# A change to a kernel

A Trainium2 kernel in raw Bass. Each change is traced through the code before it is run; then its result is given, and at the end why.

## The inputs

From the reference program:

~~~python
kernel_name = 'mk_gps_d2_gnn_r64_843e61'
~~~

The reference program's inputs, by name, type and shape:

~~~text
x: float32 [128, 768]
src: int32 [2048]
dst: int32 [2048]
L0_gnn_W1: float32 [768, 6144]
L0_gnn_a_src1: float32 [8, 768]
L0_gnn_a_dst1: float32 [8, 768]
L0_gnn_b1: float32 [6144]
L0_gnn_W2: float32 [6144, 768]
L0_gnn_a_src2: float32 [1, 768]
L0_gnn_a_dst2: float32 [1, 768]
L0_gnn_b2: float32 [768]
L0_mix_Wqkv: float32 [2304, 768]
L0_mix_Wp: float32 [768, 768]
L0_mix_bp: float32 [768]
L0_mix_w_q: float32 [12, 64]
L0_mix_w_k: float32 [12, 64]
L0_ffn_w_router: float32 [8, 768]
L0_ffn_expert_bias: float32 [8]
L0_ffn_Wg: float32 [8, 1536, 768]
L0_ffn_Wu: float32 [8, 1536, 768]
L0_ffn_Wd: float32 [8, 768, 1536]
L0_ffn_sg: float32 [1536, 768]
L0_ffn_su: float32 [1536, 768]
L0_ffn_sd: float32 [768, 1536]
L1_gnn_W1: float32 [768, 256]
L1_gnn_a_src1: float32 [4, 64]
L1_gnn_a_dst1: float32 [4, 64]
L1_gnn_b1: float32 [256]
L1_gnn_W2: float32 [256, 256]
L1_gnn_a_src2: float32 [1, 256]
L1_gnn_a_dst2: float32 [1, 256]
L1_gnn_b2: float32 [256]
L1_gnn_Wm1: float32 [256, 256]
L1_gnn_bm1: float32 [256]
L1_gnn_Wm2: float32 [256, 768]
L1_gnn_bm2: float32 [768]
L1_mix_w_qkv: float32 [768, 2304]
L1_mix_w_proj: float32 [768, 768]
L1_mix_b_proj: float32 [768]
L1_ffn_P: float32 [8, 768, 16]
L1_ffn_C: float32 [8, 64, 16]
L1_ffn_W1: float32 [8, 64, 16, 32]
L1_ffn_b1: float32 [8, 64, 32]
L1_ffn_W2: float32 [8, 64, 32, 16]
L1_ffn_b2: float32 [8, 64, 16]
L1_ffn_G1: float32 [128, 256]
L1_ffn_g1b: float32 [256]
L1_ffn_G2: float32 [256, 768]
L1_ffn_g2b: float32 [768]
~~~

## The kernel

This version passes the check below. Parts that the changes do not touch are left out, as marked.

~~~python
from contextlib import ExitStack
import concourse.bass as bass
from concourse import mybir
P = 128
N = 128
D = 768
KD = D // P
HALF = D // 2
SLOT = 3072
R = 6
S = 3
H0 = 8
FS = 27
FB = 512
QKV0 = 0
TAIL0 = 27
FFN0 = 32
L1 = FFN0 + 3 * FS
NCH = L1 + 12
F32 = mybir.dt.float32
F32R = mybir.dt.float32r
BF16 = mybir.dt.bfloat16
I32 = mybir.dt.int32
U32 = mybir.dt.uint32
ALU = mybir.AluOpType
ACT = mybir.ActivationFunctionType
AX = mybir.AxisListType.X
PC = {}
_at = 0
for _n, _w in (("a1T", 96), ("b1", P), ("wr", 48), ("ebias", 8), ("gb1", 2), ("gb2", 2), ("bm1", 2), ("fg1b", 2)):
    PC[_n] = (_at, _at + _w)
    _at += _w
NSMALL = _at
FP, FB2, FCST = 2048, 2048 + D, 2048 + D + P
FCC, FG1 = 2048, 2560
FW2, FG2 = (2048, 0), 1024
PR0 = 1536
EPS = 1e-5
UNITS = 32
BIG = -1e30
SPREAD = (5, 4, 7)
WHOLE = 3 * D
HALVED = (0, 1, 2, 3, 5, 7)
LO_HALVED = HALVED + (FFN0, FFN0 + 1)
BLOCK = [(j, P * i) for j, n in enumerate((4, 2, 4, 2, 4)) for i in range(n)] + [(1, 0), (1, P)]
def chunk_len(c):
    if c in (4, 6, 8, 30, L1, L1 + 5):
        return 1536
    if c == L1 + 6:
        return FCST + 1
    if c == NCH - 1:
        return 2560
    return SLOT
def landed_at(c):
    return 16 * (c // R + 1)
def build(nc, x_d, src_d, dst_d, stream_d, small_d, wqb_d, wk_d, rows_d, ga_d, brow_d, wsm_d, w13_d, out_d):
    with ExitStack() as ctx:
        def sb(name, shape, dt=F32):
            return ctx.enter_context(nc.sbuf_tensor(name, shape, dt))
        def sem(name):
            return ctx.enter_context(nc.semaphore(name))
        ps = ctx.enter_context(nc.psum_tensor("ps", [P, 8, 512], F32))
        raw = sb("raw", [P, R, SLOT])
        whi = sb("whi", [P, S, SLOT], F32R)
        wlo = sb("wlo", [P, S, SLOT], F32R)
# ... lines 66 to 69 left out
        xres = sb("xres", [P, D])
# ... lines 71 to 75 left out
        iota = sb("iota", [P, P])
# ... lines 77 to 79 left out
        stat = sb("stat", [P, 160])
# ... lines 81 to 88 left out
        gqm = sb("gqm", [P, D])
        def sm(name):
            a, b = PC[name]
            return small[:, a:b]
# ... lines 93 to 97 left out
        bst = stat[:, 24:36]
        mv = stat[:, 36:38]
        rstd = stat[:, 38:39]
        mhalf = stat[:, 39:51]
        comb = stat[:, 51:78]
        veps = stat[:, 78:79]
        mixa = stat[:, 80:92]
        mst = stat[:, 92:96]
        edg = stat[:, 96:128]
        awt = sb("awt", [12, P])
        wkb = gz[:, 384:384 + D]
        zt1, ATs, dg = gz[:, 0:P], gz[:, P:2 * P], gz[:, 2 * P:3 * P]
        hsf = hsb[:].rearrange("p a n -> p (a n)")
        by_t = lambda t: t.bitcast(BF16).rearrange("p (n t) -> p n t", t=8)
        iota16, e16 = by_t(gqm[:, 0:512]), stat[:, 144:160].bitcast(BF16)
        soh = [by_t(hsf[:, 0:512]), by_t(hsf[:, 512:1024])]
        doh = [by_t(hsf[:, 1024:1536]), by_t(yb[:, 0:512])]
        asb = [hsf[:, 0:FB], hsf[:, FB:2 * FB]]
        hhb = [gz[:, 0:FB], gz[:, FB:2 * FB]]
        L1Z, L1D, L1AT = gz[:, 0:512], gz[:, 512:1024], gz[:, 1024:1536]
        gT, gT2 = yb[:, 0:256], yb[:, 256:512]
        fT = yb[:, 512:768]
        xTf = hTs
        a_rows = ((hTs[:], gqm[:]), (pa[:, 0:D], wkb))
        oT5 = qkv[:, D:D + P]
        yT, k2 = hsb[:, 0, :], hsb[:, 1, :]
        wsm = qkv[:, 0:1024]
        zz, zTs = hsb[:, 1, 0:512], gqm[:, 256:384]
        scs, se, ww = ps[:, 4, :], gz[:, 512:1024], gz[:, 1024:1536]
        def part_of(c, a, n):
            return raw[:, c % R, a:a + n]
# ... lines 129 to 136 left out
        w_ab = [whf[:, 2048 * p:2048 * (p + 1)] for p in range(4)]
        z_ab = whf[:, 8192:9216]
        wlf = wlo[:].rearrange("p s c -> p (s c)")
        expand, wTs = wlf[:, 0:2048], wlf[:, 2048:3072]
        tail_h, tail_l = (t[:].rearrange("p b n -> p (b n)")[:, 0:FB] for t in (xTh, xTl))
        cT, fold = eb[:, 0:256], eb[:, 512:576]
        tv, tden = gqm[:, 0:64], gqm[:, 64:72]
        t4 = gqm[:, 128:160]
        landed = [sem(f"landed{i}") for i in range(R)]
        hi_ready = sem("hi_ready")
        lo_ready = sem("lo_ready")
        used = sem("used")
        x_in = sem("x_in")
        first_in = {c: sem(f"first_in{c}") for c in HALVED}
        first_hi = sem("first_hi")
        first_lo = sem("first_lo")
        xf0_ready = sem("xf0_ready")
        cnt_ready = sem("cnt_ready")
        g_out = sem("g_out")
        al_ready = sem("al_ready")
        ffn_out = sem("ffn_out")
        tail_copied = sem("tail_copied")
        tail_ready = sem("tail_ready")
        edges_in = sem("edges_in")
        small_in = sem("small_in")
        wq_in = sem("wq_in")
        wk_in = sem("wk_in")
# ... lines 164 to 169 left out
        consts = sem("consts")
# ... lines 171 to 253 left out
        wcat_ready = sem("wcat_ready")
        wT_out = sem("wT_out")
        wT_copied = [sem("wT_first"), sem("wT_second")]
        c_copied = sem("c_copied")
        f_out = sem("f_out")
        f_gelu = sem("f_gelu")
        hid_out = sem("hid_out")
        gelu_done = sem("gelu_done")
        Y_out = sem("Y_out")
        spread_out = sem("spread_out")
        weighted = sem("weighted")
        def onehot_of(a):
            return (iota16, e16[:, a:a + 8].unsqueeze(1).broadcast_to([P, P, 8]))
        def wait(eng, s, v):
            if not (isinstance(v, int) and v <= 0):
                eng.wait_ge(s, v)
        class Chain:
            def __init__(self, eng, s):
                self.eng, self.s, self.base, self.k = eng, s, 0, 0
            def link(self, ins):
                self.k += 1
                ins.then_inc(self.s, 1)
                self.eng.wait_ge(self.s, self.base + self.k)
        block = ctx.enter_context(nc.Block())
        @block.sync
        def _(sp):
            def load(c, k, land_extra=0):
                n = chunk_len(k)
                sp.dma_start(raw[:, k % R, 0:n], stream_d[c, :, 0:n] if isinstance(c, int)
                             else stream_d[bass.ds(c, 1), :, 0:n].rearrange("a p n -> (a p) n")).then_inc(landed[k % R], 16)
            def load_halves(c):
                a = SLOT // 2
                sp.dma_start(raw[:, c % R, 0:a], stream_d[c, :, 0:a]).then_inc(first_in[c], 16)
                sp.dma_start(raw[:, c % R, a:SLOT], stream_d[c, :, a:SLOT]).then_inc(landed[c % R], 16)
            sp.dma_start(xres[:], x_d).then_inc(x_in, 16)
            load_halves(0)
            load_halves(1)
            sp.dma_start(edg[:, 0:16].bitcast(I32), src_d).then_inc(edges_in, 16)
            sp.dma_start(edg[:, 16:32].bitcast(I32), dst_d).then_inc(edges_in, 16)
            load_halves(2)
            sp.dma_start(pa[:, 0:D], wqb_d).then_inc(wq_in, 16)
            load_halves(3)
            load(4, 4)
            sp.dma_start(small[:], small_d).then_inc(small_in, 16)
            load_halves(5)
            sp.dma_start(wkb, wk_d).then_inc(wk_in, 16)
            sp.dma_start(brow[0:2, :], brow_d[0:2, :]).then_inc(brow_in, 16)
            sp.dma_start(brow[32:34, :], brow_d[2:4, :]).then_inc(brow_in, 16)
            sp.dma_start(brow[64:65, :], brow_d[4:5, :]).then_inc(brow_in, 16)
            def load_rows(h, p):
                at = h - 2 if isinstance(h, int) else bass.ds(h - 2, 1)
                for i in range(2):
                    row = rows_d[at, :, i * D:(i + 1) * D]
                    sp.dma_start(a_rows[p][i], row if isinstance(h, int) else row.rearrange("a p n -> (a p) n")).then_inc(row_in[p], 16)
            for c in range(R, 15):
                if c == 14:
                    sp.wait_ge(al_out, 2)
                    load_rows(2, 0)
                sp.wait_ge(lo_ready, c - R + 1)
                load_halves(c) if c in HALVED else load(c, c)
            with sp.Fori(3, H0 - 1, 2) as h:
                for k in range(R):
# ... lines 316 to 320 left out
                    else:
                        sp.wait_ge(lo_ready, 3 * h + (6 + k - R + 1))
                    load(c, 15 + k)
            for c in range(TAIL0, 34):
# ... lines 325 to 329 left out
                else:
                    sp.wait_ge(lo_ready, c - R + 1)
                load(c, c)
            with sp.Fori(34, L1 - 1, R) as c:
                for k in range(R):
                    sp.wait_ge(lo_ready, c + (k - R + 1))
                    load(c + k, 34 + k)
            for c in range(L1 - 1, L1 + 6):
                if c == L1:
                    sp.wait_ge(xn_ready, 4)
                    sp.dma_start(pa[:, 0:1024], ga_d).then_inc(ga_in, 16)
                    sp.dma_start(wsm, wsm_d).then_inc(wsm_in, 16)
                sp.wait_ge(lo_ready, c - R + 1)
                load(c, c)
            sp.wait_ge(gh_out, 1)
# ... lines 345 to 348 left out
            sp.wait_ge(mlp_out, 1)
            sp.dma_start(w1[3], w13_d).then_inc(w13_in, 16)
            for i, done in enumerate((16, 18)):
                sp.wait_ge(block_out, done)
                load(L1 + 10 + i, L1 + 10 + i)
            for half in range(2):
                sp.wait_ge(x_ready, 1 + half)
                sp.dma_start(out_d[:, half * HALF:(half + 1) * HALF], xres[:, half * HALF:(half + 1) * HALF]).then_inc(out_in, 16)
            sp.wait_ge(out_in, 32)
        @block.gpsimd
        def _(pool):
            ch = Chain(pool, pool_chain)
            nc.gpsimd.iota(iota[:], pattern=[[1, P]], base=0, channel_multiplier=0,
                           allow_small_or_imprecise_dtypes=True).then_inc(consts, 1)
            ch.link(nc.gpsimd.memset(ident[:], 0.0))
            nc.gpsimd.affine_select(out=ident[:], in_=ident[:], compare_op=ALU.not_equal, fill=1.0, base=0,
                                    pattern=[[-1, P]], channel_multiplier=1).then_inc(consts, 1)
            nc.gpsimd.memset(ones[:], 1.0).then_inc(consts, 1)
            ch.link(nc.gpsimd.memset(mhalf, -0.5))
            nc.gpsimd.memset(brow[96:97, :], 0.0).then_inc(consts, 1)
            def rsqrt(n):
                pool.wait_ge(ln_var, n)
                nc.gpsimd.tensor_tensor(rstd, veps, mhalf[:, 0:1], ALU.pow).then_inc(ln_rstd, 1)
            pool.wait_ge(consts, 4)
            rsqrt(1)
            rsqrt(2)
            rsqrt(3)
            pool.wait_ge(ffn_out, 2)
            nc.gpsimd.memset(z_ab.bitcast(F32), 0.0).then_inc(z_cleared, 1)
            for i in range(2):
                pool.wait_ge(squares, i + 1)
                nc.gpsimd.tensor_tensor(stat[:, 112 + 6 * i:118 + 6 * i], stat[:, 100 + 6 * i:106 + 6 * i], mhalf[:, 0:6],
                                        ALU.pow).then_inc(norms_ready, 1)
            rsqrt(4)
        @block.scalar
        def _(act):
            def hi(c, k, land, need=None, n=None):
                n = n or chunk_len(k)
                act.wait_ge(landed[k % R], land)
                need = c - S + 1 if need is None else need
                wait(act, used, need)
                nc.scalar.activation(whi[:, k % S, 0:n], raw[:, k % R, 0:n], ACT.Copy).then_inc(hi_ready, 1)
            def his(c):
                hi(c, c, landed_at(c))
            def copy(out, in_, s):
                nc.scalar.activation(out, in_, ACT.Copy).then_inc(s, 1)
            def xT_hi(n):
                for half in range(2):
                    act.wait_ge(xT_out, 2 * n - 1 + half)
                    copy(xTh[:, 3 * half:3 * half + 3, :].rearrange("p b n -> p (b n)"), ps[:, 2 + half, 0:HALF], xTh_ready)
            def xT_first(n):
                act.wait_ge(xT_out, 2 * n - 1)
                copy(xTf[:, 0:HALF], ps[:, 2, 0:HALF], xf_ready[0])
            def qkv_copy(i, bank):
                act.wait_ge(used, i + 1)
                n = 512 if i < 4 else 256
                copy(qkv[:, 512 * i:512 * i + n], ps[:, bank, 0:n], qkv_copied)
            def mix_softmax(n):
                act.wait_ge(mix_dve, n)
                nc.scalar.activation(awt[:], ps[0:12, 5, 128:256], ACT.Exp, bias=mst[0:12, 1:2], scale=0.125,
                                     accum_out=mst[0:12, 2:3]).then_inc(mix_act, 1)
            def h_copy(h, d, part, s, v):
                act.wait_ge(s, v)
                wait(act, agg_out, h - 1)
                n = 512 if part == 0 else 256
                copy(hsb[:, d, 512 * part:512 * part + n], ps[:, part, 0:n], h_copied)
            def soft_exp(n):
                act.wait_ge(score_ready, n)
                nc.scalar.activation(zt1, zt1, ACT.Exp, bias=nm[:, 0:1]).then_inc(exp_done, 1)
            def AT_copy(n):
                act.wait_ge(AT_out, n)
                copy(ATs, ps[:, 4, 128:256], AT_copied)
            def hT_copy(h):
                act.wait_ge(hT_out, h + 1)
                wait(act, al_out, h)
                copy(hTs[:, 0:512], ps[:, 7, :], hT_copied)
                copy(hTs[:, 512:768], ps[:, 4, 256:512], hT_copied)
            def elu_exp(n):
                act.wait_ge(agg_out, n)
                y = ps[:, 2:4, 0:HALF]
                wait(act, oTl_ready, n - 1)
                nc.scalar.activation(eb[:].rearrange("p (a n) -> p a n", a=2), y, ACT.Exp)
                nc.scalar.activation(yb[:].rearrange("p (a n) -> p a n", a=2), y, ACT.Relu).then_inc(y_ready, 1)
            def o_hi(n, free, s=used, split=True):
                act.wait_ge(elu_ready, n)
                wait(act, s, free)
                if not split:
                    nc.scalar.activation(oTh[:, 0:5 * P], yb[:, 0:5 * P], ACT.Copy, bias=-1.0)
                    nc.scalar.activation(oT5, yb[:, 5 * P:D], ACT.Copy, bias=-1.0).then_inc(oTh_ready, 1)
                else:
                    nc.scalar.activation(oTh[:], yb[:], ACT.Copy, bias=-1.0).then_inc(oTh_ready, 1)
            halves2 = (slice(0, SLOT // 2), slice(SLOT // 2, SLOT))
            def hi_half(c, half):
                if half:
                    act.wait_ge(landed[c % R], landed_at(c))
                else:
                    act.wait_ge(first_in[c], 16)
                    wait(act, used, c - S + 1)
                copy(whi[:, c % S, halves2[half]], raw[:, c % R, halves2[half]], hi_ready if half else first_hi)
            def hi_halves(c):
                hi_half(c, 0)
                hi_half(c, 1)
            hi_half(0, 0)
            xT_hi(1)
            hi_half(0, 1)
            hi_halves(1)
            hi_halves(2)
            qkv_copy(0, 0)
            hi_halves(3)
            qkv_copy(1, 1)
            his(4)
            qkv_copy(2, 2)
            hi_halves(5)
            qkv_copy(3, 3)
            mix_softmax(2)
            his(6)
            hi_half(7, 0)
            qkv_copy(4, 7)
            act.wait_ge(mix_pe, 2)
# ... lines 468 to 477 left out
            h_copy(1, 1, 0, used, 8)
            act.wait_ge(landed[10 % R], landed_at(10))
            nc.scalar.activation(whi[:, 10 % S, halves2[0]], raw[:, 10 % R, halves2[0]], ACT.Copy)
            soft_exp(1)
# ... lines 482 to 531 left out
            def silu(j, d, done):
                act.wait_ge(used, done)
                wait(act, hh_ready, j - 1)
                nc.scalar.activation(asb[d], ps[:, d, :], ACT.Silu).then_inc(silu_done, 1)
            def hT_hi(j, free):
                act.wait_ge(T_out, j + 1)
                act.wait_ge(used, free)
                copy(oTh[:, 0:FB], ps[:, 4, :], hTh_ready)
            silu(0, 0, 33)
            his(35)
            def fstep(j, c, d, k, land, last=False):
                hi(c + 2, k + 2, land(k + 2))
                silu(j, d, c + 1)
                hT_hi(j - 1, c)
                hi(c + 3, k + 3, land(k + 3))
                if not last:
                    hi(c + 4, k + 4, land(k + 4))
# ... lines 549 to 556 left out
            def relu2(out, col, name, s, n):
                act.wait_ge(s, n)
                for b in range(2):
                    nc.scalar.activation(out[:, b * P:(b + 1) * P], ps[:, 7, col + b * P:col + (b + 1) * P], ACT.Relu,
                                         bias=sm(name)[:, b:b + 1]).then_inc(relu_ready, 1)
            def q_square(bank, n, at, done):
                act.wait_ge(block_out, done)
                copy(yT[:, at:at + n], ps[:, bank, 0:n], q_copied)
                nc.scalar.activation(xn[:, at:at + n], ps[:, bank, 0:n], ACT.Square).then_inc(q_squared, 1)
            def k_square(bank, n, at, done):
                act.wait_ge(block_out, done)
                nc.scalar.activation(k2[:, at:at + n], ps[:, bank, 0:n], ACT.Square).then_inc(k_squared, 1)
            def w1_round(p):
                if p < 3:
                    act.wait_ge(landed[(L1 + 6 + p) % R], landed_at(L1 + 6 + p))
                else:
                    act.wait_ge(w13_in, 16)
                copy(w_ab[p], w1[p], w1_rounded)
# ... lines 575 to 618 left out
            def gelu(u, d):
                act.wait_ge(hid_out, u + 1)
                wait(act, Y_out, u - 3)
                nc.scalar.activation(hg[:, 512 * d:512 * d + 512], ps[:, d, :], ACT.Gelu_apprx_tanh).then_inc(gelu_done, 1)
# ... lines 623 to 637 left out
        def _(dve):
            ch = Chain(dve, dve_chain)
            link = ch.link
            V = nc.vector
            def lo(c, k, n=None):
                n = n or chunk_len(k)
                dve.wait_ge(hi_ready, c + 1)
                V.tensor_tensor(wlo[:, k % S, 0:n], raw[:, k % R, 0:n], whi[:, k % S, 0:n].bitcast(F32),
                                ALU.subtract).then_inc(lo_ready, 1)
            def los(c):
                lo(c, c)
            def add_half(half, bank):
                a = slice(half * HALF, (half + 1) * HALF)
                link(V.tensor_tensor(xres[:, a], ps[:, bank, 0:HALF], xres[:, a], ALU.add))
            def stats_half(half):
                return V.bn_stats(bst[:, 6 * half:6 * half + 6], xres[:, half * HALF:(half + 1) * HALF])
            def residual(b0, s, v):
                for half in range(2):
                    dve.wait_ge(s, v + half)
                    add_half(half, b0 + half)
                    ins = stats_half(half)
                link(ins)
            def layernorm(n):
                link(V.bn_aggr(mv, bst))
                V.tensor_scalar(veps, mv[:, 1:2], EPS, None, ALU.add).then_inc(ln_var, 1)
                dve.wait_ge(ln_rstd, n)
                for half in range(2):
                    a = slice(half * HALF, (half + 1) * HALF)
                    V.tensor_scalar(xn[:, a], xres[:, a], mv[:, 0:1], rstd, ALU.subtract, ALU.mult).then_inc(xn_ready, 1)
            def xT_lo(n):
                for half in range(2):
                    dve.wait_ge(xTh_ready, 2 * n - 1 + half)
                    b3 = slice(3 * half, 3 * half + 3)
                    V.tensor_tensor(xTl[:, b3, :].rearrange("p b n -> p (b n)"), ps[:, 2 + half, 0:HALF],
                                    xTh[:, b3, :].bitcast(F32).rearrange("p b n -> p (b n)"),
                                    ALU.subtract).then_inc(xTl_ready, 1)
            def xT_second(n):
                dve.wait_ge(xT_out, 2 * n)
                V.tensor_copy(xTf[:, HALF:D], ps[:, 3, 0:HALF]).then_inc(xf_ready[1], 1)
            def add_bias(n, b0):
                dve.wait_ge(bias_out, n)
                V.tensor_tensor(xres[:].rearrange("p (a n) -> p a n", a=2), ps[:, b0:b0 + 2, 0:HALF],
                                xres[:].rearrange("p (a n) -> p a n", a=2), ALU.add).then_inc(bias_added, 1)
            dve.wait_ge(consts, 1)
            link(V.tensor_copy(iota16, iota[:].unsqueeze(2).broadcast_to([P, P, 8])))
            dve.wait_ge(x_in, 16)
            stats_half(0)
            link(stats_half(1))
            layernorm(1)
            def lo_part(c, half):
                dve.wait_ge(hi_ready, c + 1)
                a = slice(half * (SLOT // 2), (half + 1) * (SLOT // 2))
                return V.tensor_tensor(wlo[:, c % S, a], raw[:, c % R, a], whi[:, c % S, a].bitcast(F32), ALU.subtract)
            def lo_half(c, half):
                if c in HALVED and not half:
                    dve.wait_ge(first_hi, HALVED.index(c) + 1)
                else:
                    dve.wait_ge(hi_ready, c + 1)
                a = slice(half * (SLOT // 2), (half + 1) * (SLOT // 2))
                V.tensor_tensor(wlo[:, c % S, a], raw[:, c % R, a], whi[:, c % S, a].bitcast(F32),
                                ALU.subtract).then_inc(lo_ready if half else first_lo, 1)
            def lo_halves(c):
                lo_half(c, 0)
                lo_half(c, 1)
            lo_half(0, 0)
            xT_lo(1)
            lo_half(0, 1)
            lo_halves(1)
            lo_half(2, 0)
            dve.wait_ge(edges_in, 32)
            dve.wait_ge(consts, 4)
            link(V.tensor_copy(e16, edg.bitcast(I32)))
            for i in range(2):
                V.tensor_tensor(soh[i], *onehot_of(8 * i), ALU.is_equal).then_inc(onehots, 1)
            lo_half(2, 1)
            lo_half(3, 0)
            for i in range(2):
                V.tensor_tensor(doh[i], *onehot_of(16 + 8 * i), ALU.is_equal).then_inc(onehots, 1)
            lo_half(3, 1)
            def head_scores():
                V.tensor_reduce(mixa, xn[:].rearrange("p (h c) -> p h c", c=64), AX, ALU.add).then_inc(mix_dve, 1)
            halves = lambda t: t.rearrange("p (a n) -> p a n", a=2)
            def mix_max(n_pe):
                dve.wait_ge(mix_pe, n_pe)
                link(V.tensor_reduce(mst[0:12, 0:1], ps[0:12, 5, 128:256], AX, ALU.max))
                V.tensor_scalar(mst[0:12, 1:2], mst[0:12, 0:1], -0.125, None, ALU.mult).then_inc(mix_dve, 1)
            def mix_norm(n_act):
                dve.wait_ge(mix_act, n_act)
                link(V.reciprocal(mst[0:12, 3:4], mst[0:12, 2:3]))
                V.tensor_scalar(awt[:], awt[:], mst[0:12, 3:4], None, ALU.mult).then_inc(mix_dve, 1)
            by_head = lambda t: t.rearrange("p (h c) -> p h c", c=64)
            def mix_weigh(n_act, t):
                dve.wait_ge(mix_act, n_act)
                return V.tensor_tensor(by_head(xn[:]), by_head(t), mixa.unsqueeze(2).broadcast_to([P, 12, 64]), ALU.mult)
# ... lines 732 to 759 left out
            link(V.tensor_copy(b1s[:], sm("b1")[0:112, :]))
            V.tensor_tensor(b1s[64:112, :], sm("b1")[64:112, :], b1s[64:112, :].bitcast(F32), ALU.subtract).then_inc(b1_ready, 1)
            def alpha_diag(h):
                dve.wait_ge(al_out, h + 1)
                wait(dve, E_out, h)
                link(V.tensor_copy(al[:, 0:2], ps[:, 4, 0:2]))
                V.tensor_scalar(dg, ident[:], al[:, 0:1], None, ALU.mult).then_inc(diag_ready, 1)
            def alpha_rows(h, d, landed_rows):
                dve.wait_ge(h_copied, 2 * h + 2)
                dve.wait_ge(row_in[d], landed_rows)
                src_row, dst_row = a_rows[d]
                V.scalar_tensor_tensor(xn[:], hsb[:, d, :], 1.0, dst_row, ALU.mult, ALU.mult, accum_out=al[:, 1:2])
                dve.wait_ge(elu_ready, h)
                V.scalar_tensor_tensor(eb[:], hsb[:, d, :], 1.0, src_row, ALU.mult, ALU.mult,
                                       accum_out=al[:, 0:1]).then_inc(row_free, 1)
                dve.wait_ge(row_free, h)
                dve.wait_ge(E_out, h)
                V.tensor_scalar(dg, ident[:], al[:, 0:1], None, ALU.mult).then_inc(diag_ready, 1)
            def scores(n, e_ap, z, ad):
                dve.wait_ge(E_out, n)
                link(V.scalar_tensor_tensor(z, e_ap, ad, cneg[:], ALU.add, ALU.add))
                link(V.scalar_tensor_tensor(z, z, 0.2, z, ALU.mult, ALU.max))
                V.tensor_reduce(nm[:, 0:1], z, AX, ALU.max, negate=True).then_inc(score_ready, 1)
            def weights(n, z):
                dve.wait_ge(exp_done, n)
                link(V.scalar_tensor_tensor(z, z, 1.0, cnt[:], ALU.mult, ALU.mult, accum_out=den[:, 0:1]))
                link(V.reciprocal(rcp[:, 0:1], den[:, 0:1]))
                V.tensor_scalar(z, z, rcp[:, 0:1], None, ALU.mult).then_inc(A_ready, 1)
            def elu(n):
                dve.wait_ge(y_ready, n)
                V.scalar_tensor_tensor(yb[:], eb[:], 1.0, yb[:], ALU.min, ALU.add).then_inc(elu_ready, 1)
            def o_lo(n, split=True):
                w = D if split else 5 * P
                dve.wait_ge(oTh_ready, n)
                V.scalar_tensor_tensor(oTl[:, 0:w], yb[:, 0:w], -1.0, oTh[:, 0:w].bitcast(F32), ALU.add,
                                       ALU.subtract).then_inc(oTl_ready, 1)
            V.memset(al[:, 2:3], 0.0).then_inc(row_free, 1)
            alpha_diag(0)
# ... lines 798 to 800 left out
            weights(1, zt1)
            lo_part(9, 1).then_inc(lo_ready, 1)
            dve.wait_ge(mix_pe, 6)
            dve.wait_ge(qkv_copied, 5)
# ... lines 805 to 810 left out
            def step(h, c, d, k, rows, last=False, split=False):
                lo(c + 2, k + 2, n=WHOLE)
                scores(h, ps[:, 4, P:2 * P], zt1, al[:, 1:2])
                weights(h, zt1)
                lo(c + 3, k + 3)
                if not last:
                    lo(c + 4, k + 4)
                else:
                    V.tensor_tensor(xres[:], xres[:], qkv[:, 0:D], ALU.add)
                elu(h)
                alpha_rows(h, d, rows)
                o_lo(h, split)
# ... lines 823 to 837 left out
            V.tensor_tensor(xTl[:].rearrange("p b n -> p (b n)")[:, 512:768], ps[:, 1, 0:256],
                            xTh[:].rearrange("p b n -> p (b n)")[:, 512:768].bitcast(F32), ALU.subtract).then_inc(mix_dve, 1)
            los(28)
            lo_part(29, 0)
            elu(8)
            lo_part(29, 1).then_inc(lo_ready, 1)
            o_lo(8)
            los(30)
# ... lines 846 to 892 left out
            def hT_lo(j):
                dve.wait_ge(hTh_ready, j + 1)
                V.tensor_tensor(oTl[:, 0:FB], ps[:, 4, :], oTh[:, 0:FB].bitcast(F32), ALU.subtract).then_inc(hTl_ready, 1)
            def hid(j, d, done):
                dve.wait_ge(silu_done, j + 1)
                dve.wait_ge(used, done)
                wait(dve, T_out, j - 1)
                cj = comb[:, j:j + 1] if isinstance(j, int) else stat[:, bass.ds(j + 51, 1)]
                V.scalar_tensor_tensor(hhb[d], asb[d], cj, ps[:, 2 + d, :], ALU.mult, ALU.mult).then_inc(hh_ready, 1)
            hid(0, 0, 34)
            los(35)
            def fstep(j, c, d, k, last=False):
                lo(c + 2, k + 2)
                hT_lo(j - 1)
                lo(c + 3, k + 3)
                hid(j, d, c + 2)
                if not last:
                    lo(c + 4, k + 4)
# ... lines 911 to 915 left out
            dve.wait_ge(tail_copied, 1)
            V.tensor_tensor(tail_l, ps[:, 4, :], tail_h.bitcast(F32), ALU.subtract).then_inc(tail_ready, 1)
            residual(5, ffn_out, 1)
            layernorm(3)
# ... lines 920 to 938 left out
            link(V.scalar_tensor_tensor(L1Z, L1Z, 0.2, L1Z, ALU.mult, ALU.max))
            V.tensor_reduce(nm, b4(L1Z), AX, ALU.max, negate=True).then_inc(score_ready, 1)
            sums = stat[:, 124:136]
            rn = stat[:, 112:124]
# ... lines 943 to 949 left out
            def w1_split(p):
                dve.wait_ge(w1_rounded, p + 1)
                V.scalar_tensor_tensor(w_ab[p], w_ab[p].bitcast(F32), CST, w1[p], ALU.mult, ALU.add).then_inc(w_ab_ready, 1)
            dve.wait_ge(q_squared, 2)
            V.tensor_reduce(stat[:, 100:106], b6(xn[:]), AX, ALU.add).then_inc(squares, 1)
            V.tensor_reduce(sums[:, 0:6], b6(yT), AX, ALU.add)
            dve.wait_ge(gh_copied, 2)
# ... lines 957 to 963 left out
            link(V.scalar_tensor_tensor(z, z, 0.2, z, ALU.mult, ALU.max))
            V.tensor_reduce(nm[:, 0:1], z, AX, ALU.max, negate=True).then_inc(score_ready, 1)
            dve.wait_ge(exp_done, 14)
            link(V.scalar_tensor_tensor(z, z, 1.0, cnt[:], ALU.mult, ALU.mult, accum_out=den[:, 0:1]))
# ... lines 968 to 973 left out
            dve.wait_ge(k_squared, 2)
            V.tensor_reduce(stat[:, 110:112], b6(k2[:, 512:D]), AX, ALU.add).then_inc(squares, 1)
            link(V.tensor_reduce(sums[:, 10:12], b6(ps[:, 3, 0:256]), AX, ALU.add))
            w1_split(0)
# ... lines 978 to 1007 left out
            V.tensor_tensor(zz4[:, :, 1, :], ps[:, 0, 0:P].rearrange("p (s r) -> p s r", r=16), zz4[:, :, 0, :],
                            ALU.subtract).then_inc(zz_ready, 1)
            dve.wait_ge(scores_out, 1)
            for s in range(8):
# ... lines 1012 to 1015 left out
            V.tensor_tensor(t4.rearrange("p (s k) -> p s k", k=4), v3[:, :, 0:4], v3[:, :, 0:1].broadcast_to([P, 8, 4]),
                            ALU.subtract).then_inc(top_ready, 1)
            V.tensor_tensor(by_s(se), by_s(scs), v3[:, :, 0:1].broadcast_to([P, 8, 64]), ALU.subtract).then_inc(se_ready, 1)
            link(V.memset(v3[:, :, 4:8], 3e38))
            for g in range(2):
# ... lines 1021 to 1035 left out
                link(V.tensor_copy(w4[:, :, 0, :].bitcast(F32R), w3))
                V.tensor_tensor(w4[:, :, 1, :], w3, w4[:, :, 0, :], ALU.subtract).then_inc(wcat_ready, 1)
            dve.wait_ge(wT_out, 2)
            V.tensor_copy(wTs[:, 512:1024], ps[:, 7, :]).then_inc(wT_copied[1], 1)
            def weigh_hidden(u, d):
                dve.wait_ge(gelu_done, u + 1)
                dve.wait_ge(spread_out, u + 1)
                b = hg[:, 512 * d:512 * d + 512]
                V.tensor_tensor(b, b, ps[:, SPREAD[u % 3], :], ALU.mult).then_inc(weighted, 1)
            for u in range(UNITS):
                weigh_hidden(u, u % 4)
            for half in range(2):
                dve.wait_ge(F_out, 5 + half)
                a = slice(half * HALF, (half + 1) * HALF)
                V.tensor_tensor(xres[:, a], ps[:, 2 + half, 0:HALF], xres[:, a], ALU.add).then_inc(x_ready, 1)
        @block.tensor
        def _(pe):
            mm = nc.tensor.matmul
            def ready(c):
                pe.wait_ge(lo_ready, c + 1)
            def part3(out, sh, sl, wh, wl, first, last, shared=False):
                mm(out, sh, wh, start=first, stop=False, skip_group_check=shared)
                mm(out, sh, wl, start=False, stop=False, skip_group_check=shared)
                return mm(out, sl, wh, start=False, stop=last, skip_group_check=shared)
            def up(out, k, n, xh, xl):
                for t in range(KD):
                    ins = part3(out, xh[:, t, :], xl[:, t, :], whi[:, k % S, t * n:(t + 1) * n],
                                wlo[:, k % S, t * n:(t + 1) * n], t == 0, t == KD - 1)
                return ins
            def down(banks, k, off, ts, sh, sl, first=False, last=False):
                for i, t in enumerate(ts):
                    for half in range(2):
                        a = off + i * D + half * HALF
                        ins = part3(ps[:, banks[half], 0:HALF], sh[:, t * P:(t + 1) * P], sl[:, t * P:(t + 1) * P],
                                    whi[:, k % S, a:a + HALF], wlo[:, k % S, a:a + HALF],
                                    first and i == 0, last and i == len(ts) - 1)
                return ins
            def transpose6(src, n):
                for half in range(2):
                    pe.wait_ge(xn_ready, 2 * n - 1 + half)
                    for b in range(3 * half, 3 * half + 3):
                        ins = nc.tensor.transpose(ps[:, 2 + half, (b % 3) * P:(b % 3 + 1) * P], src[:, b * P:(b + 1) * P], ident[:])
                    ins.then_inc(xT_out, 1)
            def halves_up(c, n, bank, ln=0, between=None):
                for t in range(KD):
                    if t == 0:
                        pe.wait_ge(first_lo, LO_HALVED.index(c) + 1)
                    elif t == 3:
                        if between:
                            between()
                        ready(c)
                    if ln and t % 3 == 0:
                        pe.wait_ge(xTh_ready, 2 * ln - 1 + t // 3)
                        pe.wait_ge(xTl_ready, 2 * ln - 1 + t // 3)
                    a = slice(t * n, (t + 1) * n)
                    ins = part3(ps[:, bank, 0:n], xTh[:, t, :], xTl[:, t, :], whi[:, c % S, a], wlo[:, c % S, a],
                                t == 0, t == KD - 1)
                ins.then_inc(used, 1)
            def bias(banks, row, n, first=False, last=False):
                pe.wait_ge(brow_in, 48)
                for half in range(2):
                    ins = mm(ps[:, banks[half], 0:HALF], ones[row:row + n, :], brow[row:row + n, half * HALF:(half + 1) * HALF],
                             start=first, stop=last)
                return ins
            ones16 = ones[:].bitcast(BF16)
            def keep_busy(n, bank):
                for _ in range(n):
                    mm(ps[:, bank, 0:256], ones16[:, 0:P], ones16[:, 0:256], start=True, stop=True)
            pe.wait_ge(consts, 4)
            keep_busy(10, 7)
            transpose6(xn, 1)
            keep_busy(9, 7)
            def up_chunk(c, k, n, bank):
                ready(c)
                up(ps[:, bank, 0:n], k, n, xTh, xTl).then_inc(used, 1)
            def to_rows(v):
                pe.wait_ge(mix_dve, v)
                nc.tensor.transpose(ps[0:12, 5, 128:256], mixa, ident[:]).then_inc(mix_pe, 1)
            def to_columns(v):
                pe.wait_ge(mix_dve, v)
                nc.tensor.transpose(ps[:, 5, 256:268], awt[:], ident[0:12, 0:12]).then_inc(mix_pe, 1)
            def total(v):
                pe.wait_ge(mix_dve, v)
                for half in range(2):
                    ins = mm(ps[:, 5 + half, 0:HALF], ones[:], xn[:, half * HALF:(half + 1) * HALF], start=True, stop=True)
                ins.then_inc(mix_pe, 1)
            def src_spread(h, n):
                pe.wait_ge(diag_ready, n)
                mm(ps[:, 4, P:2 * P], ones[:], dg, start=True, stop=True).then_inc(E_out, 1)
            def A_transpose(n):
                pe.wait_ge(A_ready, n)
                nc.tensor.transpose(ps[:, 4, P:2 * P], zt1, ident[:]).then_inc(AT_out, 1)
            def h_transpose(h, d):
                pe.wait_ge(h_copied, 2 * h + 2)
                wait(pe, hT_copied, 2 * h)
                for b in range(4):
                    nc.tensor.transpose(ps[:, 7, b * P:(b + 1) * P], hsb[:, d, b * P:(b + 1) * P], ident[:])
                wait(pe, AT_copied, h)
                for b in range(4, 6):
                    ins = nc.tensor.transpose(ps[:, 4, (b - 2) * P:(b - 1) * P], hsb[:, d, b * P:(b + 1) * P], ident[:])
                ins.then_inc(hT_out, 1)
            def aggregate(h, d):
                pe.wait_ge(AT_copied, h + 1)
                wait(pe, y_ready, h)
                for b in range(KD):
                    out = ps[:, 2 + b // 3, (b % 3) * P:(b % 3 + 1) * P]
                    mm(out, hsb[:, d, b * P:(b + 1) * P], ATs, start=True, stop=False)
                    r = pick[:, 6 * h + b:6 * h + b + 1] if isinstance(h, int) else pick[:, bass.ds(h * 6 + b, 1)]
                    ins = mm(out, b1s[:], r.broadcast_to([112, P]), start=False, stop=True)
                ins.then_inc(agg_out, 1)
            def alphas(h):
                pe.wait_ge(hT_copied, 2 * h + 2)
                for b in range(KD):
                    a = (small[:, 12 * h + 2 * b:12 * h + 2 * b + 2] if isinstance(h, int)
                         else small[:, bass.ds(h * 12 + 2 * b, 2)])
                    ins = mm(ps[:, 4, 0:2], hTs[:, b * P:(b + 1) * P], a, start=b == 0, stop=b == KD - 1)
                ins.then_inc(al_out, 1)
            def zero_start(banks):
                for b in banks:
                    mm(ps[:, b, 508:512], brow[96:97, 0:P], brow[96:97, 0:4], start=True, stop=False)
            halves_up(0, 512, 0, ln=1)
            halves_up(1, 512, 1)
            halves_up(2, 512, 2)
            for i in range(2):
                pe.wait_ge(onehots, 3 + i)
                for t in range(8):
                    ins = mm(ps[:, 4, 0:P], doh[i][:, :, t], soh[i][:, :, t], start=i + t == 0, stop=i + t == 8)
            ins.then_inc(count_out, 1)
            halves_up(3, 512, 3)
            to_rows(1)
            up_chunk(4, 4, 256, 7)
            pe.wait_ge(qkv_copied, 1)
            halves_up(5, 512, 0, between=lambda: to_columns(3))
            total(4)
            pe.wait_ge(qkv_copied, 2)
            up_chunk(6, 6, 256, 1)
            pe.wait_ge(qkv_copied, 5)
            pe.wait_ge(small_in, 16)
            pe.wait_ge(cnt_ready, 1)
# ... lines 1175 to 1228 left out
            def down_half(half, bank, k, off, ts, sh, sl, last=False):
                for i, t in enumerate(ts):
                    a = off + i * D + half * HALF
                    ins = part3(ps[:, bank, 0:HALF], sh[:, t * P:(t + 1) * P], sl[:, t * P:(t + 1) * P],
                                whi[:, k % S, a:a + HALF], wlo[:, k % S, a:a + HALF], False, last and i == len(ts) - 1)
                return ins
            pe.wait_ge(oTl_ready, 8)
            for half in range(2):
# ... lines 1237 to 1243 left out
                ins = down_half(half, 5 + half, 30, 0, (4, 5), oTh, oTl, last=True)
                ins.then_inc(used if half else g_out, 1)
            ready(31)
            down((0, 1), 31, 0, (2, 3), xhf, xlf)
# ... lines 1248 to 1253 left out
            for half in range(2):
                mm(ps[:, half, 0:HALF], ATs, hsb[:, 0, half * HALF:(half + 1) * HALF], start=False, stop=True).then_inc(F_out, 1)
            zero_start((5, 6))
            keep_busy(14, 7)
            transpose6(xn, 2)
            keep_busy(8, 7)
            def T(j, d):
                pe.wait_ge(hh_ready, j + 1)
                wait(pe, hTl_ready, j)
                for b in range(4):
                    ins = nc.tensor.transpose(ps[:, 4, b * P:(b + 1) * P], hhb[d][:, b * P:(b + 1) * P], ident[:])
                ins.then_inc(T_out, 1)
# ... lines 1266 to 1273 left out
            def fstep(j, c, d, k):
                wait(pe, silu_done, j - 1)
                up_chunk(c, k, 512, d)
                T(j - 1, 1 - d)
                up_chunk(c + 1, k + 1, 512, 2 + d)
                ready(c + 2)
                pe.wait_ge(hTl_ready, j)
                down((5, 6), k + 2, 0, (0, 1, 2, 3), oTh, oTl).then_inc(used, 1)
# ... lines 1282 to 1300 left out
            keep_busy(4, 7)
            bias((0, 1), 32, 2, first=True, last=True).then_inc(bias_out, 1)
            keep_busy(12, 7)
            transpose6(xn, 3)
            keep_busy(5, 7)
            def there(c):
                pe.wait_ge(landed[c % R], landed_at(c))
            there(L1)
            for t in range(KD):
# ... lines 1310 to 1313 left out
            def qkv_block(j):
                i = j // 4
                c, n = L1 + 1 + i, 512 if i < 4 else 256
                if j % 4 == 0:
                    there(c)
                for t in range(KD):
                    ins = mm(ps[:, BLOCK[j][0], BLOCK[j][1]:BLOCK[j][1] + P], part_of(c, t * n + (j % 4) * P, P), xTf[:, t * P:(t + 1) * P],
                             start=t == 0, stop=t == KD - 1)
                ins.then_inc(block_out, 1)
# ... lines 1323 to 1325 left out
            pe.wait_ge(diag_ready, 10)
            mm(ps[:, 6, :], ones[:], L1D, start=True, stop=True).then_inc(spread4_out, 1)
            for j in range(2, 7):
                qkv_block(j)
# ... lines 1330 to 1347 left out
            pe.wait_ge(diag_ready, 11)
            mm(ps[:, 6, 0:P], ones[:], L1D[:, 0:P], start=True, stop=True).then_inc(spread4_out, 1)
            qkv_block(10)
            qkv_block(11)
# ... lines 1352 to 1368 left out
            def rows_768(lhs, rhs, first, last):
                for half in range(2):
                    ins = mm(ps[:, 2 + half, 0:HALF], lhs, rhs[:, half * HALF:(half + 1) * HALF], start=first, stop=last)
                return ins
# ... lines 1373 to 1392 left out
            keep_busy(4, 4)
            bias((6, 7), 64, 1, first=True, last=True).then_inc(bias_out, 1)
            keep_busy(16, 4)
            transpose6(xn, 4)
# ... lines 1397 to 1405 left out
            pe.wait_ge(zT_copied, 1)
            mm(ps[:, 4, :], zTs, CB, start=True, stop=True).then_inc(scores_out, 1)
            pe.wait_ge(zz_ready, 1)
            for p in range(4):
# ... lines 1410 to 1412 left out
            def hidden(u):
                wait(pe, gelu_done, u - 3)
                b, g = unit(u)
                for i in range(2):
                    p = 2 * g + i
                    ins = mm(ps[:, u % 4, 256 * i:256 * i + 256], w_ab[p][:, b * P:(b + 1) * P], z_ab[:, 256 * p:256 * p + 256],
                             start=True, stop=True)
                ins.then_inc(hid_out, 1)
            def spread_weights(u):
                wait(pe, weighted, u - 2)
                b, g = unit(u)
                mm(ps[:, SPREAD[u % 3], :], expand[:, b * P:(b + 1) * P], wTs[:, 512 * g:512 * g + 512],
                   start=True, stop=True).then_inc(spread_out, 1)
            def project(u, last=False):
                pe.wait_ge(weighted, u + 1)
                b, g = unit(u)
                for s4 in range(4):
                    at = (16 * s4 + b) * 16
                    ins = mm(ps[32 * s4:32 * s4 + 16, 6, g * P:(g + 1) * P], W2[g][:, at:at + 16],
                             hg[:, 512 * (u % 4) + s4 * P:512 * (u % 4) + (s4 + 1) * P], start=False, stop=last,
                             skip_group_check=True)
                ins.then_inc(Y_out, 1)
# ... lines 1435 to 1479 left out
def kernel(**inputs):
# ... lines 1481 to 1484 left out
    def up(w, c0, n):
        return w[:, c0:c0 + n].reshape(KD, P, n).transpose(1, 0, 2).reshape(P, KD * n)
    def down(w, k0, n):
        return w[k0 * P:(k0 + n) * P].reshape(n, P, D).transpose(1, 0, 2).reshape(P, n * D)
    stream = np.zeros((NCH, P, SLOT), np.float32)
    def put(c, *parts):
        at = 0
        for p in parts:
            stream[c, :, at:at + p.shape[1]] = p
            at += p.shape[1]
        assert at == chunk_len(c)
    def put_qkv(cs, w):
        for i, c in enumerate(cs):
            put(c, up(w, 512 * i, 512 if i < 4 else 256))
# ... lines 1499 to 1570 left out
    aps = [nc.dram_tensor(k, v.shape, mybir.dt.from_np(v.dtype), kind="ExternalInput").ap() for k, v in arrays.items()]
    out = nc.dram_tensor("out_d", (N, D), F32, kind="ExternalOutput").ap()
# ... lines 1573 to 1575 left out
~~~

## The check

Each version is built for the chip and then run in the instruction-level simulator with its race detector on. The run must end, and the outputs must be finite and agree with the reference within bounds. A version can fail by a data race, a semaphore race, a deadlock, NaN or inf, wrong values, a read of memory that it has not written, or a refusal by the build. The simulator fills memory that was never written with NaN and refuses most reads of bytes that still belong to an earlier tile. The race detector takes semaphore waits and drains, with what follows from them, as order. Queue order serves between TensorE's matmuls and transposes, except in the row-tile case below; on another engine it does not order a compute instruction's write after an earlier compute instruction's read, whatever the distance. It also counts as data races, when nothing orders them, two engines on one PSUM bank and 32-partition quadrant, reads included; two matmuls from different row tiles of one tiling mode into one bank and quadrant; and two Pool instructions in which different Q7 cores both read or both write the same 16 partitions, the cores being counted from each operand's start partition. A wait on an engine's compute instruction covers its earlier compute instructions. Most reads of SBUF or PSUM bytes last written under another tensor's name are refused, padding included.

## Change 1, to the kernel above

~~~diff
--- before.py
+++ after.py
@@ -40,7 +40,8 @@
 BIG = -1e30
 SPREAD = (5, 4, 7)
 WHOLE = 3 * D
-HALVED = (0, 1, 2, 3, 5, 7)
+HALVED = (1, 2, 3, 5, 7)
+PIECE = 1024
 LO_HALVED = HALVED + (FFN0, FFN0 + 1)
 BLOCK = [(j, P * i) for j, n in enumerate((4, 2, 4, 2, 4)) for i in range(n)] + [(1, 0), (1, P)]
 def chunk_len(c):
@@ -108,8 +109,7 @@
         wkb = gz[:, 384:384 + D]
         zt1, ATs, dg = gz[:, 0:P], gz[:, P:2 * P], gz[:, 2 * P:3 * P]
         hsf = hsb[:].rearrange("p a n -> p (a n)")
-        by_t = lambda t: t.bitcast(BF16).rearrange("p (n t) -> p n t", t=8)
-        iota16, e16 = by_t(gqm[:, 0:512]), stat[:, 144:160].bitcast(BF16)
+        by_t = lambda t: t.bitcast(BF16).rearrange("p (t n) -> p t n", t=8)
         soh = [by_t(hsf[:, 0:512]), by_t(hsf[:, 512:1024])]
         doh = [by_t(hsf[:, 1024:1536]), by_t(yb[:, 0:512])]
         asb = [hsf[:, 0:FB], hsf[:, FB:2 * FB]]
@@ -148,6 +148,9 @@
         used = sem("used")
         x_in = sem("x_in")
         first_in = {c: sem(f"first_in{c}") for c in HALVED}
+        pieces_in = sem("pieces_in")
+        pieces_hi = sem("pieces_hi")
+        pieces_lo = sem("pieces_lo")
         first_hi = sem("first_hi")
         first_lo = sem("first_lo")
         xf0_ready = sem("xf0_ready")
@@ -263,7 +266,7 @@
         spread_out = sem("spread_out")
         weighted = sem("weighted")
         def onehot_of(a):
-            return (iota16, e16[:, a:a + 8].unsqueeze(1).broadcast_to([P, P, 8]))
+            return (iota[:].unsqueeze(1).broadcast_to([P, 8, P]), edg[:, a:a + 8].unsqueeze(2).broadcast_to([P, 8, P]))
         def wait(eng, s, v):
             if not (isinstance(v, int) and v <= 0):
                 eng.wait_ge(s, v)
@@ -285,8 +288,11 @@
                 a = SLOT // 2
                 sp.dma_start(raw[:, c % R, 0:a], stream_d[c, :, 0:a]).then_inc(first_in[c], 16)
                 sp.dma_start(raw[:, c % R, a:SLOT], stream_d[c, :, a:SLOT]).then_inc(landed[c % R], 16)
-            sp.dma_start(xres[:], x_d).then_inc(x_in, 16)
-            load_halves(0)
+            for half in range(2):
+                sp.dma_start(xres[:, half * HALF:(half + 1) * HALF], x_d[:, half * HALF:(half + 1) * HALF]).then_inc(x_in, 16)
+            for i in range(3):
+                sp.dma_start(raw[:, 0, i * PIECE:(i + 1) * PIECE], stream_d[0, :, i * PIECE:(i + 1) * PIECE]).then_inc(
+                    pieces_in if i < 2 else landed[0], 16)
             load_halves(1)
             sp.dma_start(edg[:, 0:16].bitcast(I32), src_d).then_inc(edges_in, 16)
             sp.dma_start(edg[:, 16:32].bitcast(I32), dst_d).then_inc(edges_in, 16)
@@ -358,12 +364,12 @@
         @block.gpsimd
         def _(pool):
             ch = Chain(pool, pool_chain)
-            nc.gpsimd.iota(iota[:], pattern=[[1, P]], base=0, channel_multiplier=0,
-                           allow_small_or_imprecise_dtypes=True).then_inc(consts, 1)
             ch.link(nc.gpsimd.memset(ident[:], 0.0))
             nc.gpsimd.affine_select(out=ident[:], in_=ident[:], compare_op=ALU.not_equal, fill=1.0, base=0,
                                     pattern=[[-1, P]], channel_multiplier=1).then_inc(consts, 1)
             nc.gpsimd.memset(ones[:], 1.0).then_inc(consts, 1)
+            nc.gpsimd.iota(iota[:], pattern=[[1, P]], base=0, channel_multiplier=0,
+                           allow_small_or_imprecise_dtypes=True).then_inc(consts, 1)
             ch.link(nc.gpsimd.memset(mhalf, -0.5))
             nc.gpsimd.memset(brow[96:97, :], 0.0).then_inc(consts, 1)
             def rsqrt(n):
@@ -448,9 +454,17 @@
             def hi_halves(c):
                 hi_half(c, 0)
                 hi_half(c, 1)
-            hi_half(0, 0)
+            def hi_piece(i):
+                if i < 2:
+                    act.wait_ge(pieces_in, 16 * (i + 1))
+                else:
+                    act.wait_ge(landed[0], 16)
+                a = slice(i * PIECE, (i + 1) * PIECE)
+                copy(whi[:, 0, a], raw[:, 0, a], pieces_hi if i < 2 else hi_ready)
+            hi_piece(0)
             xT_hi(1)
-            hi_half(0, 1)
+            hi_piece(1)
+            hi_piece(2)
             hi_halves(1)
             hi_halves(2)
             qkv_copy(0, 0)
@@ -678,10 +692,9 @@
                 dve.wait_ge(bias_out, n)
                 V.tensor_tensor(xres[:].rearrange("p (a n) -> p a n", a=2), ps[:, b0:b0 + 2, 0:HALF],
                                 xres[:].rearrange("p (a n) -> p a n", a=2), ALU.add).then_inc(bias_added, 1)
-            dve.wait_ge(consts, 1)
-            link(V.tensor_copy(iota16, iota[:].unsqueeze(2).broadcast_to([P, P, 8])))
             dve.wait_ge(x_in, 16)
             stats_half(0)
+            dve.wait_ge(x_in, 32)
             link(stats_half(1))
             layernorm(1)
             def lo_part(c, half):
@@ -699,14 +712,23 @@
             def lo_halves(c):
                 lo_half(c, 0)
                 lo_half(c, 1)
-            lo_half(0, 0)
+            def lo_piece(i):
+                if i < 2:
+                    dve.wait_ge(pieces_hi, i + 1)
+                else:
+                    dve.wait_ge(hi_ready, 1)
+                a = slice(i * PIECE, (i + 1) * PIECE)
+                V.tensor_tensor(wlo[:, 0, a], raw[:, 0, a], whi[:, 0, a].bitcast(F32),
+                                ALU.subtract).then_inc(pieces_lo if i < 2 else lo_ready, 1)
+            lo_piece(0)
             xT_lo(1)
-            lo_half(0, 1)
+            lo_piece(1)
+            lo_piece(2)
             lo_halves(1)
             lo_half(2, 0)
             dve.wait_ge(edges_in, 32)
             dve.wait_ge(consts, 4)
-            link(V.tensor_copy(e16, edg.bitcast(I32)))
+            link(V.tensor_copy(edg, edg.bitcast(I32)))
             for i in range(2):
                 V.tensor_tensor(soh[i], *onehot_of(8 * i), ALU.is_equal).then_inc(onehots, 1)
             lo_half(2, 1)
@@ -1078,7 +1100,12 @@
                     ins.then_inc(xT_out, 1)
             def halves_up(c, n, bank, ln=0, between=None):
                 for t in range(KD):
-                    if t == 0:
+                    if c == 0:
+                        if t in (0, 2):
+                            pe.wait_ge(pieces_lo, 1 + t // 2)
+                        elif t == 4:
+                            ready(0)
+                    elif t == 0:
                         pe.wait_ge(first_lo, LO_HALVED.index(c) + 1)
                     elif t == 3:
                         if between:
@@ -1159,7 +1186,7 @@
             for i in range(2):
                 pe.wait_ge(onehots, 3 + i)
                 for t in range(8):
-                    ins = mm(ps[:, 4, 0:P], doh[i][:, :, t], soh[i][:, :, t], start=i + t == 0, stop=i + t == 8)
+                    ins = mm(ps[:, 4, 0:P], doh[i][:, t, :], soh[i][:, t, :], start=i + t == 0, stop=i + t == 8)
             ins.then_inc(count_out, 1)
             halves_up(3, 512, 3)
             to_rows(1)
~~~

### Trace

1. Hunks in order.
- Constants: `HALVED` loses 0; `PIECE = 1024` is new; `LO_HALVED` shrinks with it.
- `by_t` changes from `p (n t)` to `p (t n)`. The names `iota16` (in `gqm`) and `e16` (in `stat`) go.
- Semaphores `pieces_in`, `pieces_hi`, `pieces_lo` are added; `first_in[0]` disappears.
- `onehot_of` reads `iota` and `edg` with shape [P, 8, P].
- SP: `xres` arrives in two DMAs on `x_in`. Chunk 0 arrives in three: two on `pieces_in`, one on `landed[0]`.
- Pool: `iota` moves behind the `ones` memset.
- ACT: `hi_piece(0..2)` replaces `hi_half(0, *)`.
- DVE: the iota copy goes; a second `x_in` wait is added; `lo_piece` replaces `lo_half(0, *)`; `edg` is converted in place.
- PE: `halves_up` has a branch for c = 0, and the count matmuls index `[:, t, :]`.

2. Indices after `HALVED = (1, 2, 3, 5, 7)`. `hi_half(c, 0)` increments `first_hi` for 1, 2, 3, 5, 7 in that order on ACT. `lo_half` waits `HALVED.index(c) + 1`: chunk 1 waits 1, chunk 3 waits 3, chunk 7 waits 5. Chunk 0 no longer increments `first_hi`, so the counts agree. On PE, `first_lo` for chunk 1 waits 1 and chunk 5 waits 4, where chunks 1, 2, 3, 5 have incremented. FFN0 would wait 6, one below its former 7, as its predecessors now add 5. The lines that emit its first half are left out, but both sides come from `LO_HALVED` and the increments, and both dropped by one.

3. Widths of chunk 0. The pieces are 0:1024, 1024:2048, 2048:3072, which sum to SLOT = 3072. In `halves_up(0, 512, ...)` t = 0, 1 read 0:1024 after `pieces_lo` >= 1. Then t = 2 waits `1 + 2 // 2` = 2 and covers 1024:2048 with t = 3; t = 4 waits `ready(0)`, `lo_ready` >= 1, for 2048:3072. The `ln` waits at t = 0 and 3 sit in a separate `if` and remain. On the PE side each read has its writer awaited.

4. ACT to DVE for chunk 0. `pieces_hi` is raised by two ACT activations on one engine and awaited as 1 then 2; `pieces_lo` likewise comes from DVE alone. These increments come from one engine in sequence, and a wait on an engine's compute instruction covers its earlier compute instructions. The third piece raises `hi_ready` to 1, and `lo_piece(2)` waits `hi_ready` >= 1. Chunk 1's second half makes 2 as before. No counter is off.

5. `landed[0]` gets 16 from the third piece, and `hi_piece(2)` waits for 16. The next DMA on `landed[0]` is chunk 6, issued after `lo_ready` >= 1, which follows that wait. `landed_at(6)` = 32. The semaphore has one DMA in flight at a time.

6. `pieces_in` is different. SP issues, back to back and with no wait between them,
`sp.dma_start(raw[:, 0, i * PIECE:(i + 1) * PIECE], ...).then_inc(pieces_in if i < 2 else landed[0], 16)`
so pieces 0 and 1 are in flight together and each adds 16 to the one semaphore. ACT then does `act.wait_ge(pieces_in, 16 * (i + 1))`, thus 16 for piece 0. Does 16 mean that piece 0 has landed? The Trainium skill's page on DMA bandwidth and descriptors says that a DMA's 16 are separate +1 writes from engines that finish independently, and that two DMAs in flight on one semaphore can let such a wait pass early, because the later one's completions fill the count. For a 128-partition piece, k = 16: 15 engines of piece 0 plus one of piece 1 make 16 while some partitions of `raw[:, 0, 0:1024]` are still missing. Issue from one SP queue does not close it, since completion is not FIFO per issuing engine. The wait for 32 is sound; the wait for 16 is not.

7. The same shape stands earlier on `x_in`. Two DMAs of `xres` halves, 16 each, are issued back to back. DVE has `dve.wait_ge(x_in, 16)`, then `stats_half(0)`, then `dve.wait_ge(x_in, 32)`. The first wait can be met by increments of either half. Before the change one DMA made up the whole 16. The replaced chunk 0 load also put its two halves on `first_in[0]` and `landed[0]`, separate semaphores.

8. Are the printed shared semaphores any guide? `edges_in` takes two DMAs but is awaited only at 32; `brow_in` takes three and is awaited at 48; `out_in` at 32. Those are full totals, which no partial mix can meet. The two new waits are the ones at a partial count.

9. The remaining places. Pool still makes four `consts` increments (affine_select, ones, iota, brow), and DVE waits `consts` >= 4 before its first use of `iota`; the removed `consts` >= 1 wait guarded only the removed copy.

10. `link(V.tensor_copy(edg, edg.bitcast(I32)))` reads and writes stat columns 96:128 at identical addresses with 4-byte elements, so no element lands on one not yet read. The link orders the following one-hots, and `edges_in` >= 32 covers both loads.

11. One-hots: 512 fp32 columns give 1024 bf16, split 8 x 128. `iota` broadcast over t and `edg[:, a:a + 8]` broadcast over n both have [P, 8, P]. `doh[i][:, t, :]` and `soh[i][:, t, :]` are [128, 128] with the same meaning as the earlier `[:, :, t]`. Source at 0 and 8, destination at 16 and 24, match `edg`'s layout. Values stay right.

12. Weighing: nothing blocks, shapes are legal, and the arithmetic is unchanged. The fault is structural and holds on every schedule: `x_in` >= 16 and `pieces_in` >= 16 can each be met by different DMAs' increments. The resulting early reads of `xres` and `raw` would also be data races, but the wait itself is the first thing at fault, met at `x_in` on DVE or `pieces_in` on ACT. The forecast is a semaphore race.

Verdict before the run: it fails with a semaphore race (chance of passing: 5 in 100).

### Result

The version failed with a semaphore race.

~~~text
SemaphoreRace: DVE (I-822) waits for semaphore $109 x_in >= 16, which can be met by SP (I-52) (incremented it to 16) and also by SP (I-53) (incremented it to 32): on hardware the wait may pass after either.
~~~

## Trying a fix

Steps 6 and 7 found this fault. The message names step 7's instance: SP I-52 and I-53 both add 16 to x_in, awaited by DVE I-822. Each partially awaited DMA that is in flight together with another on its semaphore gets its own semaphore here, so piece 1 on pieces_in is separated too.

~~~diff
--- before.py
+++ after.py
@@ -148,6 +148,7 @@
         used = sem("used")
         x_in = sem("x_in")
+        x_second = sem("x_second")
         first_in = {c: sem(f"first_in{c}") for c in HALVED}
-        pieces_in = sem("pieces_in")
+        pieces_in = [sem(f"pieces_in{i}") for i in range(2)]
         pieces_hi = sem("pieces_hi")
         pieces_lo = sem("pieces_lo")
@@ -290,8 +291,9 @@
                 sp.dma_start(raw[:, c % R, a:SLOT], stream_d[c, :, a:SLOT]).then_inc(landed[c % R], 16)
             for half in range(2):
-                sp.dma_start(xres[:, half * HALF:(half + 1) * HALF], x_d[:, half * HALF:(half + 1) * HALF]).then_inc(x_in, 16)
+                sp.dma_start(xres[:, half * HALF:(half + 1) * HALF], x_d[:, half * HALF:(half + 1) * HALF]).then_inc(
+                    x_second if half else x_in, 16)
             for i in range(3):
                 sp.dma_start(raw[:, 0, i * PIECE:(i + 1) * PIECE], stream_d[0, :, i * PIECE:(i + 1) * PIECE]).then_inc(
-                    pieces_in if i < 2 else landed[0], 16)
+                    pieces_in[i] if i < 2 else landed[0], 16)
             load_halves(1)
             sp.dma_start(edg[:, 0:16].bitcast(I32), src_d).then_inc(edges_in, 16)
@@ -457,5 +459,5 @@
             def hi_piece(i):
                 if i < 2:
-                    act.wait_ge(pieces_in, 16 * (i + 1))
+                    act.wait_ge(pieces_in[i], 16)
                 else:
                     act.wait_ge(landed[0], 16)
@@ -695,5 +697,5 @@
             dve.wait_ge(x_in, 16)
             stats_half(0)
-            dve.wait_ge(x_in, 32)
+            dve.wait_ge(x_second, 16)
             link(stats_half(1))
             layernorm(1)
~~~

Each of the two xres halves and the first two pieces of chunk 0 now owns a semaphore, and every wait for 16 asks for one DMA's full count. The split loads and the piece order stay. Two more semaphores are used, against the 256 on the core, of which some are reserved, and a total that is not printed. A left-out line might also rely on x_in or on the former chain and first_hi counts, and a hidden second fault could surface. The printed counts agree, so passing is likely. Chance of passing: 85 in 100.

The patched version passed the check.

The pass bears out that the wait for 16 on `x_in`, which the message names, was at fault, and that no other fault stops the simulated run of the patched version; the patched version was not run on a chip. The patch cures it: each awaited load has its own count, and no wait is added on another load. The split loads and the piece order stay, at the price of two more semaphores. The `pieces_in` hunk was not tested apart from the `x_in` hunk.

## Why change 1 failed

A completion count of 16 is a sum of +1 writes by engines that finish independently, so with two DMAs in flight on one semaphore a partial total does not show which has landed; this is the rule of the Trainium skill's DMA page. Before the change, one DMA supplied the whole of `x_in`, and the halves of chunk 0 counted on separate semaphores. On a chip, `stats_half(0)` could read columns not yet landed and give wrong statistics.

The trace in hindsight. Steps 6 and 7 decided it: both found a wait at a partial count, and the run stopped at the one of step 7. Recounted: three pieces of 1024 make 3072; `landed_at(6)` is 16 * (6 // 6 + 1) = 32; the `first_hi` waits of 1, 3 and 5 for chunks 1, 3 and 7 match `HALVED`; Pool's `consts` increments are four. The patched version keeps the in-place `edg` copy, the `[P, 8, P]` one-hots and the moved `iota`, so the claims of steps 9 to 11 are borne out in the simulator. Step 2 rested on left-out lines for FFN0, and the pass bears it out too. The `pieces_in` race has no message of its own, and the patched version does not have it.

To carry over. When one DMA is split so that a consumer can start on the first part, check whether the parts, in flight together, share a semaphore that is awaited below its full total.
